# A change to a kernel

A Trainium2 kernel in raw Bass. Each change is traced through the code before it is run; then its result is given, and at the end why.

## The inputs

From the reference program:

~~~python
kernel_name = 'mk_flamingo_gated_d2_seqx_r8_0c19dd'
~~~

The reference program's inputs, by name, type and shape:

~~~text
x: float32 [16, 64, 256]
ctx_1024: float32 [16, 64, 128]
mask_BxS2_bf1: bool [16, 64]
g_xattn: float32 [2]
g_ffn: float32 [2]
L0_xattn_Wq: float32 [256, 2048]
L0_xattn_Wk: float32 [128, 2048]
L0_xattn_Wv: float32 [128, 2048]
L0_xattn_Wo: float32 [2048, 256]
L0_xattn_gq: float32 [128]
L0_xattn_gk: float32 [128]
L0_ffn_weight: float32 [256, 256]
L0_ffn_scale: float32 [256]
L1_xattn_Wq: float32 [256, 2048]
L1_xattn_Wk: float32 [128, 1024]
L1_xattn_Wv: float32 [128, 1024]
L1_xattn_Wo: float32 [2048, 256]
L1_ffn_Wq: float32 [256, 256]
L1_ffn_Wk: float32 [256, 256]
L1_ffn_Wv: float32 [256, 256]
L1_ffn_Wo: float32 [256, 256]
L1_ffn_w_ln1: float32 [256]
L1_ffn_w_ln2: float32 [256]
L1_ffn_Wr: float32 [8, 256]
L1_ffn_Wg: float32 [8, 512, 256]
L1_ffn_Wu: float32 [8, 512, 256]
L1_ffn_Wd: float32 [8, 256, 512]
~~~

## The kernel

This version passes the check below. Parts that the changes do not touch are left out, as marked.

~~~python
from contextlib import ExitStack
import concourse.bass as bass
from concourse import mybir
F32 = mybir.dt.float32
F32R = mybir.dt.float32r
BF16 = mybir.dt.bfloat16
I32 = mybir.dt.int32
U32 = mybir.dt.uint32
U8 = mybir.dt.uint8
ALU = mybir.AluOpType
ACT = mybir.ActivationFunctionType
AX = mybir.AxisListType
# ... lines 13 to 28 left out
def build(nc, a):
    with ExitStack() as ctx:
# ... lines 31 to 92 left out
        wk_raw = reg_b[:, :]
# ... lines 94 to 105 left out
        wk_h, wk_l = w_r[:, 1024:1280], w_r[:, 1280:1536]
# ... lines 107 to 113 left out
        attn_raw = reg_a[:, 2048:4096]
# ... lines 115 to 126 left out
        aw = act_r[:, 4096:8192].rearrange("p (w s n) -> p w s n", w=4, s=2)
        aw_h = aw[:, :, 0, :].rearrange("p w (k n) -> p w k n", k=KC)
        aw_l = aw[:, :, 1, :].rearrange("p w (k n) -> p w k n", k=KC)
# ... lines 130 to 139 left out
        R = psum[4:8]
        def y_tile(t):
            return Y[t // 2][:, DM * (t % 2):DM * (t % 2 + 1)]
        def f(ap):
            return ap.bitcast(F32)
        ld = {n: sem("ld_" + n) for n in (
            "x0", "x1", "ident", "ctx", "ctx_tok", "gqk", "small", "wq0", "wk0", "wv0", "wo0", "wq0_rest", "wk0_rest", "wf",
            "wq1", "wk1", "wv1", "wo1", "attn", "wr", "gu", "dn")}
        stored = sem("stored")
        S = {n: sem(n) for n in (
            "stats", "var_eps", "rstd", "normed", "rms_var", "rms_rstd",
            "xT_mm", "xT_high", "xT_low",
            "halves", "zeroed", "gates", "gqk", "mask_add", "mask_any", "ctx_high", "ctx_low",
            "vo0_mm", "vo0", "m1_mm", "m1", "vo1_mm", "vo1",
            "wf_high", "wf_low", "wf_scaled", "ffn_mm", "ffn_sumsq", "ffn_len0", "ffn_len", "ffn_tanh",
            "aw_high", "aw_low", "qk2_mm", "q2", "k2", "v2_mm", "v2", "vs_mm", "vs_a", "vs_v",
# ... lines 156 to 160 left out
        LAYER = ("wk_low", "proj", "squares", "sumsq", "sumsq_eps", "rnorm", "scaled", "qk_mm", "qk",
                 "scores", "masked", "smax", "sub", "exp", "ssum", "srec0", "srec", "prob",
                 "pt_mm", "pt_a", "pt_v", "av_mm", "ac_high", "ac_low", "o_mm", "w_high", "w_low", "vo_high", "vo_low")
        L0 = {k: sem("a0_" + k) for k in LAYER}
        L1 = {k: sem("a1_" + k) for k in LAYER if k not in ("wk_low", "squares", "sumsq", "sumsq_eps", "rnorm", "scaled", "qk_mm")}
# ... lines 166 to 174 left out
        def xT_half(part, k, hf):
            return part[:, k, HALF * hf:HALF * (hf + 1)]
        block = ctx.enter_context(nc.Block())
        @block.sync
        def _(sp):
            def load(name, dst, src):
                sp.dma_start(dst, src).then_inc(ld[name], 16)
# ... lines 182 to 185 left out
            load("wq0", wq_raw[:, 0:1024], a["wq0"][:, 0:1024])
            load("wk0", wk_raw[:, 0:512], a["wk0"][:, 0:512])
            load("wv0", wv_raw, a["wv0T"])
            load("wo0", wo_raw, a["wo0"])
            load("wq0_rest", wq_raw[:, 1024:4096], a["wq0"][:, 1024:4096])
            load("wk0_rest", wk_raw[:, 512:2048], a["wk0"][:, 512:2048])
# ... lines 192 to 207 left out
            load("attn", attn_raw, a["wattn"])
# ... lines 209 to 218 left out
                sp.wait_ge(S["out_ready"], hf + 1)
                sp.dma_start(ov[:, 4 * hf:4 * hf + 4, :], norm_buf[:, 4 * hf:4 * hf + 4, :]).then_inc(stored, 16)
            sp.wait_ge(stored, 32)
        class Unit:
            def __init__(self, i, c):
                self.i, self.c = i, c
            def at(self, off):
                return Unit(self.i, self.c + off)
            def there(self):
                return not isinstance(self.i, int) or 0 <= 2 * self.i + self.c < UNITS
            def count(self, per, k):
                return self.i * (2 * per) + (self.c * per + k)
            def after_zero(self, per, k):
                return not isinstance(self.i, int) or self.count(per, k) > 0
            def half(self):
                return self.c % 2
            def first(self):
                return isinstance(self.i, int) and 2 * self.i + self.c in (0, 1)
        def step_is(n, k):
# ... lines 238 to 243 stand in the diff
        def pipeline(eng, step, lead):
            if lead == 3:
                step(Unit(-2, 1))
            for i in (-1, 0, 1):
                for c in (0, 1):
                    step(Unit(i, c))
            with eng.Fori(2, PAIRS - 2) as i:
                for c in (0, 1):
                    step(Unit(i, c))
            for i in (PAIRS - 2, PAIRS - 1, PAIRS):
                for c in (0, 1):
                    step(Unit(i, c))
        @block.tensor
        def _(pe):
            def split_mm(out, lh, ll, rh, rl, start, stop):
                pe.matmul(out, lh, rh, start=start, stop=False, skip_group_check=True)
                pe.matmul(out, lh, rl, start=False, stop=False, skip_group_check=True)
                return pe.matmul(out, ll, rh, start=False, stop=stop, skip_group_check=True)
            def x_transposes(norm, halves=(0, 1), banks=R):
                for hf in halves:
                    for k in range(KC):
                        for t in range(4):
                            pe.wait_ge(S["normed"], 8 * norm + 4 * hf + t + 1)
                            ins = pe.transpose(banks[2 * hf + k][:, P * t:P * (t + 1)],
# ... lines 268 to 274 stand in the diff
                    b = 8 * n.half() + 2 * j
                    ins = pe.transpose(bank[:, P * j:P * (j + 1)],
                                       probs[:, b:b + 2, :].rearrange("p b k -> p (b k)"), ident[:, :])
                ins.then_inc(L["pt_mm"], 1)
            def attend(L, n, part, bank):
                pe.wait_ge(L["pt_a"], n.count(1, 1))
                pe.wait_ge(L["pt_v"], n.count(1, 1))
                for jj in range(2):
                    j = 2 * part + jj
                    ins = pe.matmul(bank[:, 256 * jj:256 * (jj + 1)], ctx_tok[:, 4 * n.half() + j, :],
                                    probsT[:, j, :, :].rearrange("p b (h q) -> p h b q", h=2), start=True, stop=True)
                ins.then_inc(L["av_mm"], 1)
            def project_out(L, n, tiles):
                pe.wait_ge(L["ac_low"], n.count(2, 2))
                pe.wait_ge(L["vo_low"], n.i + (n.c // 2 + 1))
                for j in tiles:
                    t = 4 * n.half() + j
                    for hh in range(2):
                        ins = split_mm(y_tile(t), ac_h[:, hh, t, :], ac_l[:, hh, t, :], vo_h[:, hh, :], vo_l[:, hh, :],
                                       start=n.first() and t % 2 == 0 and hh == 0, stop=False)
                if tiles[-1] == 3:
                    ins.then_inc(L["o_mm"], 1)
            def project_qk(u, j, bank):
                t = 4 * u.half() + j
                if j == 0:
                    pe.wait_ge(L0["w_low"], u.i + (u.c // 2 + 1))
                    pe.wait_ge(L0["wk_low"], u.i + (u.c // 2 + 1))
# ... lines 302 to 304 left out
                split_mm(bank[:, 256:512], ctxT_h[:, P * t:P * (t + 1)], ctxT_l[:, P * t:P * (t + 1)],
                         wk_h, wk_l, True, True).then_inc(L0["proj"], 1)
# ... lines 307 to 311 left out
            def vo_product(n, j):
                g = vo_turn(n, j)
                if g is not None:
                    if g == 0:
                        pe.wait_ge(ld["wv0"], 16)
                        pe.wait_ge(ld["wo0"], 16)
# ... lines 318 to 324 left out
            def step0(n):
# ... lines 326 to 341 left out
                    pe.wait_ge(L0["squares"], u2.count(4, 4))
                if n.there():
                    probs_T(L0, n, R[3])
                if um2.there():
                    project_out(L0, um2, (3,))
                if u3.there():
                    if u1.there():
                        pe.wait_ge(L0["sub"], u1.count(1, 1))
                    project_qk(u3, 0, R[0])
                    vo_product(n, 0)
                if n.there():
                    if u2.there():
                        pe.wait_ge(L0["qk"], u2.count(4, 2))
                    elif um.there():
                        pe.wait_ge(L0["ac_low"], um.count(2, 2))
                    attend(L0, n, 0, R[2])
                if u2.there():
                    pe.wait_ge(L0["qk"], u2.count(4, 1))
                    qk_T(u2, 2, R[1])
                if u3.there():
# ... lines 362 to 367 stand in the diff
                if u2.there():
                    if u3.there():
                        pe.wait_ge(L0["squares"], u3.count(4, 1))
                    else:
                        pe.wait_ge(L0["sub"], u1.count(1, 1))
                    qk_T(u2, 3, R[0])
                if um.there():
                    project_out(L0, um, (0,))
                if n.there():
                    if u2.there():
                        pe.wait_ge(L0["qk"], u2.count(4, 3))
                    attend(L0, n, 1, R[1])
                if um.there():
                    project_out(L0, um, (1,))
                if u3.there():
                    if n.there():
                        pe.wait_ge(L0["ac_low"], n.count(2, 1))
                    project_qk(u3, 2, R[2])
                    vo_product(n, 2)
                if um.there():
                    project_out(L0, um, (2,))
                if u3.there():
                    pe.wait_ge(L0["squares"], u3.count(4, 2))
                    project_qk(u3, 3, R[3])
            pe.wait_ge(S["xT_low"], 2)
            pe.wait_ge(S["ctx_low"], 1)
            pe.wait_ge(ld["ctx_tok"], 16)
            pipeline(pe, step0, 3)
            pe.wait_ge(ld["wq1"], 16)
            pe.wait_ge(ld["wk1"], 16)
            def m1_product(g):
                for k in range(KC):
                    for hh in range(2):
                        o = P * (2 * k + hh)
                        w = DM * (2 * g + hh) + P * k
                        ins = pe.matmul(R[g % 4][:, o:o + P], wq_raw[:, w:w + P], wk1T[:, CD * g:CD * (g + 1)],
                                        start=True, stop=True)
                ins.then_inc(S["m1_mm"], 1)
# ... lines 406 to 414 stand in the diff
                    ins = split_mm(y_tile(t), xT_h[:, k, P * t:P * (t + 1)], xT_l[:, k, P * t:P * (t + 1)],
                                   wf_h[:, k, :], wf_l[:, k, :], k == 0, k == KC - 1)
                ins.then_inc(S["ffn_mm"], 1)
            for g in range(4, PAIRS):
                m1_product(g)
            pe.wait_ge(ld["wv1"], 16)
            pe.wait_ge(ld["wo1"], 16)
            for g in range(PAIRS):
                pe.wait_ge(*((S["m1"], g + 5) if g < 4 else (S["vo1"], g - 3)))
                for hh in range(2):
                    h = 2 * g + hh
                    ins = pe.matmul(R[g % 4][:, DM * hh:DM * (hh + 1)], wv1T[:, CD * g:CD * (g + 1)],
# ... lines 427 to 433 stand in the diff
                for k in range(KC):
                    ins = split_mm(bank[:, :], wq_h[:, k, P * hh:P * (hh + 1)], wq_l[:, k, P * hh:P * (hh + 1)],
                                   xT_half(xT_h, k, u.half()), xT_half(xT_l, k, u.half()), k == 0, k == KC - 1)
                ins.then_inc(L1["proj"], 1)
            def step1(n):
                u1, u2, um = n.at(1), n.at(2), n.at(-1)
                B = [R[(2 * n.half() + k) % 4] for k in range(4)]
                if u1.there():
                    pe.wait_ge(L1["qk"], u1.count(2, 2))
                    for j in range(4):
                        for b in range(2):
                            t = 4 * u1.half() + j
                            ins = pe.matmul(B[0][:, 64 * (2 * j + b):64 * (2 * j + b + 1)],
                                            qT_v[:, t, b, :, :].rearrange("p h q -> p (h q)"),
                                            ctxT[:, SQ * (2 * t + b):SQ * (2 * t + b + 1)], start=True, stop=True)
                    ins.then_inc(L1["scores"], 1)
                if u2.there():
                    project_t(u2, 0, B[1])
                if n.there():
                    if um.there():
                        pe.wait_ge(L1["ac_low"], um.count(2, 1))
                    probs_T(L1, n, B[2])
                if um.there():
# ... lines 457 to 462 stand in the diff
                    if u1.there():
                        pe.wait_ge(L1["masked"], u1.count(1, 1))
                    attend(L1, n, 0, B[0])
                    if u2.there():
                        pe.wait_ge(L1["qk"], u2.count(2, 1))
                    attend(L1, n, 1, B[1])
                if um.there():
# ... lines 470 to 480 stand in the diff
                            ins = split_mm(bank[:, :], aw_h[:, w, k, P * oc:P * (oc + 1)],
                                           aw_l[:, w, k, P * oc:P * (oc + 1)],
                                           xT_half(xT_h, k, hf), xT_half(xT_l, k, hf), k == 0, k == KC - 1)
                        ins.then_inc(S["qk2_mm"], 1)
            def self_scores(t):
                pe.wait_ge(S["kexp_v"], t + 1)
                pe.wait_ge(S["kexp_p"], t + 1)
                pe.wait_ge(S["q2"], 2 * (t // 4) + 2)
                if t >= 2:
                    pe.wait_ge(S["s2_sub"], t - 1)
                for oc in range(KC):
                    bank = Y[2 * (t % 2) + oc]
                    pe.matmul(bank[:, :], ident_b[:, :], causal[:, :].unsqueeze(1).broadcast_to([P, 8, SQ]),
                              start=True, stop=False, skip_group_check=True)
                    for b in range(2):
                        c = SQ * (2 * t + b)
                        ins = pe.matmul(bank[64 * b:64 * (b + 1), :], qT2[:, oc, c:c + SQ],
                                        kexp[:, t % 2, b, oc, :], start=False, stop=True, skip_group_check=True)
                ins.then_inc(S["s2_mm"], 1)
            pe.wait_ge(ld["small"], SMALL)
# ... lines 501 to 529 left out
            for t in range(NT + 1):
# ... lines 531 to 550 left out
                if t == NT - 1:
                    pe.wait_ge(S["s2_sub"], NT - 1)
                    x_transposes(4, (0,), Y)
# ... lines 554 to 582 left out
            x_transposes(4, (1,), Y)
# ... lines 584 to 607 left out
        def _(act):
            def copy(out, in_, scale=None):
                if scale is None:
                    return act.activation(out, in_, ACT.Copy)
                return act.activation(out, in_, ACT.Copy, scale=scale)
            def load(name, dst, src):
                act.dma_start(dst, src).then_inc(ld[name], 16)
            def x_high(turn, w=None, halves=(0, 1), banks=R):
                for hf in halves:
                    for k in range(KC):
                        act.wait_ge(S["xT_mm"], 4 * turn + 2 * hf + k + 1)
                        copy(xT_half(xT_h, k, hf), banks[2 * hf + k][:, :],
                             None if w is None else w_ln[:, w, k:k + 1]).then_inc(S["xT_high"], 1)
# ... lines 621 to 623 left out
            act.wait_ge(ld["ctx"], 16)
            copy(ctxT_h, ctxT[:, :]).then_inc(S["ctx_high"], 1)
            def vo_out(n, j):
                g = vo_turn(n, j)
                if g is not None:
                    act.wait_ge(S["vo0_mm"], g + 1)
                    copy(vo0[:, 512 * g:512 * (g + 1)], Y[g % 4][:, :]).then_inc(S["vo0"], 1)
            def vo_high(L, src, n):
                if n.c == 1 and pair_there(n.i):
                    if not isinstance(n.i, int) or n.i > 0:
                        act.wait_ge(L["o_mm"], n.i * 2)
                    copy(vo_h.rearrange("p h n -> p (h n)"), src[:, bass.ds(n.i * 512, 512)]).then_inc(L["vo_high"], 1)
            def split_exp(L, u1):
                act.wait_ge(L["sub"], u1.count(1, 1))
                p = probs[:, 8 * u1.half():8 * u1.half() + 8, :]
                act.activation(p, p, ACT.Exp, scale=float(HD) ** -0.5).then_inc(L["exp"], 1)
            def probs_T(L, n, bank):
                act.wait_ge(L["pt_mm"], n.count(1, 1))
                copy(probsT[0:64, :, 0, :], bank[0:64, :].rearrange("p (j n) -> p j n", j=4)).then_inc(L["pt_a"], 1)
            def attended(L, n, part, bank):
                act.wait_ge(L["av_mm"], n.count(2, part + 1))
                t = 4 * n.half() + 2 * part
# ... lines 646 to 651 stand in the diff
                copy(w_r[:, 0:512], wq_raw[:, bass.ds(j * 512, 512)])
                copy(wk_h, wk_raw[:, bass.ds(j * 256, 256)]).then_inc(L0["w_high"], 1)
            def step0(n):
                u1, u2, u3 = n.at(1), n.at(2), n.at(3)
                def take(j, bank):
                    act.wait_ge(L0["proj"], u3.count(4, j + 1))
                    copy(raw[:, j, :, :].rearrange("p g d -> p (g d)"), bank[:, :])
                    if u3.after_zero(4, j - 1):
                        act.wait_ge(L0["sumsq"], u3.count(4, j - 1))
                    act.activation(squares[:, j % 2, :, :].rearrange("p g d -> p (g d)"), bank[:, :],
                                   ACT.Square, scale=float(HD) ** -0.5).then_inc(L0["squares"], 1)
                def qk_out(j, bank):
                    act.wait_ge(L0["qk_mm"], u2.count(4, j + 1))
                    t = 4 * u2.half() + j
                    for g, dst, scale in ((0, qT_v, gqk[:, 0:1]), (1, kT_v, None)):
                        ins = copy(dst[:, t, :, :, :].rearrange("p b h q -> p h b q"),
                                   bank[:, 256 * g:256 * (g + 1)].rearrange("p (h b q) -> p h b q", h=2, b=2), scale)
                    ins.then_inc(L0["qk"], 1)
                if u2.there():
# ... lines 671 to 678 left out
                vo_out(n, 0)
                vo_high(L0, vo0, n)
                if n.there():
                    attended(L0, n, 0, R[2])
                if u2.there():
                    qk_out(2, R[1])
                if u3.there():
                    take(1, R[3])
                vo_out(n, 1)
                if u2.there():
                    qk_out(3, R[0])
                if n.there():
                    attended(L0, n, 1, R[1])
                if u3.there():
                    take(2, R[2])
                    vo_out(n, 2)
                    take(3, R[3])
                if step_is(n, 3):
                    act.wait_ge(ld["small"], SMALL)
# ... lines 698 to 707 stand in the diff
            copy(w_r[:, 4608:5120], wf_raw).then_inc(S["wf_high"], 1)
            act.wait_ge(L0["vo_low"], PAIRS)
            def m1_out(g):
                act.wait_ge(S["m1_mm"], g + 1)
                copy(m1[:, 512 * g:512 * (g + 1)], R[g % 4][:, :]).then_inc(S["m1"], 1)
            def w_high1(j):
                copy(w_r[:, 0:512], m1[:, bass.ds(j * 512, 512)]).then_inc(L1["w_high"], 1)
            def ffn_tanh(hf):
                act.wait_ge(S["ffn_len"], hf + 1)
                act.activation(tiny[:, 2, 4 * hf:4 * hf + 4], tiny[:, 1, 4 * hf:4 * hf + 4],
                               ACT.Tanh).then_inc(S["ffn_tanh"], 1)
            for g in range(4):
                m1_out(g)
            x_high(1)
            for t in range(NT):
                act.wait_ge(S["ffn_mm"], t // 2 * 2 + 2)
                act.activation(qT[:, DM * t:DM * (t + 1)], y_tile(t), ACT.Square,
                               accum_out=tiny[:, 0, t:t + 1]).then_inc(S["ffn_sumsq"], 1)
                if t == 5:
# ... lines 727 to 740 stand in the diff
                B = [R[(2 * n.half() + k) % 4] for k in range(4)]
                vo_high(L1, vo1, n)
                def t_out(hh, bank):
                    act.wait_ge(L1["proj"], u2.count(2, hh + 1))
                    t = 4 * u2.half()
                    copy(qT_v[:, t:t + 4, :, hh, :].rearrange("p t b q -> p (t b) q"),
                         bank[:, :].rearrange("p (tb q) -> p tb q", q=SQ)).then_inc(L1["qk"], 1)
                if u2.there():
                    t_out(0, B[1])
                if u1.there():
                    split_exp(L1, u1)
                if n.there():
                    probs_T(L1, n, B[2])
                if u2.there():
                    t_out(1, B[3])
                if n.c == 1 and pair_there(n.i + 2):
                    act.wait_ge(L1["proj"], u2.count(2, 2))
                    w_high1(n.i + 2)
# ... lines 759 to 764 stand in the diff
            for hf in range(2):
                for oc in range(KC):
                    act.wait_ge(S["qk2_mm"], 4 * hf + oc + 1)
                    copy(qT2[:, oc, HALF * hf:HALF * (hf + 1)], (Y, R)[hf][oc][:, :]).then_inc(S["q2"], 1)
            def self_exp(t):
                act.wait_ge(S["s2_sub"], t + 1)
                act.activation(probs2[:, t % 2, :], probs2[:, t % 2, :], ACT.Exp,
                               scale=float(AD) ** -0.5).then_inc(S["s2_exp"], 1)
            for g in range(4):
                act.wait_ge(S["v2_mm"], g + 1)
                copy(v_sb[:, 2 * g:2 * g + 2, :].rearrange("p t n -> p (t n)"), R[g][:, :]).then_inc(S["v2"], 1)
                if g == 1:
                    self_exp(0)
            act.wait_ge(S["zeroed"], 3)
            for g in range(4):
                act.wait_ge(S["vs_mm"], g + 1)
                copy(vexp_v[0:64, 4 * g + 1:4 * g + 4:2, :, 0, :], v_parts(R[g])[0:64, :, :, 0, :]).then_inc(S["vs_a"], 1)
            act.wait_ge(ld["gu"], 16)
            act.wait_ge(L1["o_mm"], UNITS)
            for ic in range(IC):
                copy(w_r[:, 512 * ic:512 * (ic + 1)], gu_raw[:, 512 * ic:512 * (ic + 1)]).then_inc(S["gu_high"], 1)
            act.wait_ge(ld["wr"], 16)
            copy(wr_h.rearrange("p k n -> p (k n)"), wr_raw[:, :, :].rearrange("p k n -> p (k n)")).then_inc(S["wr_high"], 1)
            def rms_normed(hf):
                act.wait_ge(S["rstd"], 2 * 4 + hf + 1)
                for t in range(4 * hf, 4 * hf + 4):
                    copy(nb[:, t, :], x1[:, t, :], rstd[:, t:t + 1]).then_inc(S["normed"], 1)
            for t in range(NT + 1):
                if t < NT:
                    act.wait_ge(S["pt2_mm"], t + 1)
                    copy(pt2[t % 2][:, 0:512], R[0][:, :])
                    copy(pt2[t % 2][:, 512:1024], R[1][:, :]).then_inc(S["pt2"], 1)
                if t >= 1:
                    act.wait_ge(S["hT_mm"], t)
                    copy(hT_h[:, t - 1, :, :].rearrange("p k n -> p (k n)"), R[3][:, 0:DM]).then_inc(S["hT_high"], 1)
                if t + 1 < NT:
                    self_exp(t + 1)
                if t < NT:
                    act.wait_ge(S["av2_mm"], t + 1)
                    copy(nb[:, t, :], R[2][:, 0:DM]).then_inc(S["h2"], 1)
                if t == NT - 2:
                    rms_normed(0)
            x_high(4, 1, (0,), Y)
            rms_normed(1)
            def expert_unit(u, splits, between=None):
# ... lines 810 to 814 left out
                def high(ic):
                    act.wait_ge(S["prod"], u.count(4, ic + 1))
                    copy(hx_h[:, u.half(), ic, :], prod_buf[:, ic, :]).then_inc(S["act_high"], 1)
                    if splits:
                        act.wait_ge(S["gu_mm"], u.count(8, 2 * ic + 2))
                        if ic == 0:
                            act.wait_ge(ld["gu"], u.i * 16 + 32)
                        copy(w_r[:, 512 * ic:512 * (ic + 1)], gu_raw[:, 512 * ic:512 * (ic + 1)]).then_inc(S["gu_high"], 1)
                for ic in range(IC):
                    silu(ic)
                    if ic >= 1:
                        high(ic - 1)
                    if ic == 1 and between:
                        between()
                high(IC - 1)
            def down_high(e):
                act.wait_ge(ld["dn"], e * 16 + 16)
                if not isinstance(e, int) or e > 0:
                    act.wait_ge(S["y_mm"], e * 8)
                copy(w_r[:, 4096:5120], dn_raw).then_inc(S["dn_high"], 1)
# ... lines 835 to 837 left out
            expert_unit(Unit(0, 0), False, lambda: x_high(4, 1, (1,), Y))
# ... lines 839 to 848 left out
        def _(dve):
# ... lines 850 to 857 left out
            def normalise(hf, src, dst, scale=rstd):
                for t in range(4 * hf, 4 * hf + 4):
                    dve.tensor_scalar(dst[:, t, :], src[:, t, :], mean_var[:, t, 0:1], scale[:, t:t + 1],
                                      ALU.subtract, ALU.mult).then_inc(S["normed"], 1)
            def x_low(turn, w=None, halves=(0, 1), banks=R):
                for hf in halves:
                    for k in range(KC):
                        dve.wait_ge(S["xT_high"], 4 * turn + 2 * hf + k + 1)
                        bank = banks[2 * hf + k][:, :]
                        if w is None:
                            ins = dve.tensor_tensor(xT_half(xT_l, k, hf), bank, f(xT_half(xT_h, k, hf)), ALU.subtract)
                        else:
                            ins = dve.scalar_tensor_tensor(out=xT_half(xT_l, k, hf), in0=bank, scalar=w_ln[:, w, k:k + 1],
                                                           in1=f(xT_half(xT_h, k, hf)), op0=ALU.mult, op1=ALU.subtract)
# ... lines 872 to 892 left out
            norm_in(0, lambda hf: dve.wait_ge(ld[f"x{hf}"], 16))
            dve.wait_ge(ld["gqk"], 16)
            dve.tensor_tensor(gqk[:, :], gq_gk[:, 0:1], gq_gk[:, 1:2], ALU.mult).then_inc(S["gqk"], 1)
            dve.wait_ge(S["zeroed"], 1)
            def sub_max(L, u1, src):
# ... lines 898 to 900 left out
                dve.tensor_tensor(probs[:, 8 * c:8 * c + 8, :], src,
                                  smax[:, c, :].unsqueeze(2).broadcast_to([P, 8, SQ]), ALU.subtract).then_inc(L["sub"], 1)
# ... lines 903 to 911 left out
            def attended(L, n, part, bank):
                dve.wait_ge(L["ac_high"], n.count(2, part + 1))
                t = 4 * n.half() + 2 * part
                dve.tensor_tensor(ac_l[:, :, t:t + 2, :].rearrange("p h t n -> p t h n"),
                                  bank[:, :].rearrange("p (t h n) -> p t h n", t=2, h=2),
                                  f(ac_h[:, :, t:t + 2, :]).rearrange("p h t n -> p t h n"),
                                  ALU.subtract).then_inc(L["ac_low"], 1)
            def wk_low(j):
                dve.wait_ge(L0["w_high"], j + 1)
                dve.tensor_tensor(wk_l, wk_raw[:, bass.ds(j * 256, 256)], f(wk_h), ALU.subtract).then_inc(L0["wk_low"], 1)
            def step0(n):
                u1, u2, u3 = n.at(1), n.at(2), n.at(3)
                def sum_squares(u, j):
                    dve.wait_ge(L0["squares"], u.count(4, j + 1))
                    dve.tensor_reduce(sumsq[:, j, :], squares[:, j % 2, :, :], AX.X, ALU.add).then_inc(L0["sumsq"], 1)
                def scale(u, j):
                    dve.wait_ge(L0["rnorm"], u.count(2, j // 2 + 1))
                    dve.tensor_tensor(raw[:, j, :, :], raw[:, j, :, :],
                                      rnorm[:, j, :].unsqueeze(2).broadcast_to([P, 4, HD]),
                                      ALU.mult).then_inc(L0["scaled"], 1)
                if u1.there():
                    dve.wait_ge(L0["scores"], u1.count(1, 1))
                    sub_max(L0, u1, R[0][:, :].rearrange("p (b k) -> p b k", b=8))
                if n.c == 1 and pair_there(n.i + 2):
                    wk_low(n.i + 2)
                if n.there():
                    probs_T(L0, n, R[3])
                if u2.there():
                    scale(u2, 2)
                    scale(u2, 3)
                if n.c == 1 and pair_there(n.i):
                    dve.wait_ge(L0["vo_high"], n.i + 1)
                    dve.tensor_tensor(vo_l.rearrange("p h n -> p (h n)"), vo0[:, bass.ds(n.i * 512, 512)],
                                      f(vo_h.rearrange("p h n -> p (h n)")), ALU.subtract).then_inc(L0["vo_low"], 1)
                if u1.there():
                    sum_exp(L0, u1)
                    dve.reciprocal(srec[:, u1.half(), :], ssum[:, u1.half(), :]).then_inc(L0["srec"], 1)
                if u3.there():
                    sum_squares(u3, 0)
                if n.there():
                    attended(L0, n, 0, R[2])
                if u3.there():
                    sum_squares(u3, 1)
                if n.there():
                    attended(L0, n, 1, R[1])
                if u3.there():
# ... lines 958 to 961 left out
                if step_is(n, 3):
                    dve.wait_ge(ld["small"], SMALL)
                    dve.tensor_reduce(mask_any[:, :], mask_u8[:, :].rearrange("p (b k) -> p b k", b=NB), AX.X,
                                      ALU.max).then_inc(S["mask_any"], 1)
                    dve.tensor_scalar(mask_add[:, :, :].rearrange("p b k -> p (b k)"), mask_u8[:, :], 1.0, BIG,
                                      ALU.subtract, ALU.mult).then_inc(S["mask_add"], 1)
# ... lines 968 to 970 left out
            def add_ffn(hf):
# ... lines 972 to 977 left out
                dve.wait_ge(S["ffn_tanh"], hf + 1)
# ... lines 979 to 1014 left out
            for hf in range(2):
                dve.wait_ge(S["rstd"], 2 * 3 + hf + 1)
                for t in range(4 * hf, 4 * hf + 4):
                    ins = dve.tensor_scalar(x1[:, t, :], x_res[:, t, :], mean_var[:, t, 0:1], rstd[:, t:t + 1],
                                            ALU.subtract, ALU.mult)
# ... lines 1020 to 1029 left out
            def self_softmax(t):
# ... lines 1031 to 1039 left out
                for oc in range(KC):
                    ins = dve.tensor_tensor(p[:, 8 * oc:8 * oc + 8, :], scores[oc],
                                            row_max[:, t % 2, 8 * oc:8 * oc + 8].unsqueeze(2).broadcast_to([P, 8, SQ]),
                                            ALU.subtract)
# ... lines 1044 to 1079 left out
            for t in range(NT + 1):
# ... lines 1081 to 1084 left out
                if t >= 1:
                    dve.wait_ge(S["hT_high"], t)
                    dve.tensor_tensor(hT_l[:, t - 1, :, :].rearrange("p k n -> p (k n)"), R[3][:, 0:DM],
                                      f(hT_h[:, t - 1, :, :].rearrange("p k n -> p (k n)")),
                                      ALU.subtract).then_inc(S["hT_low"], 1)
# ... lines 1090 to 1094 left out
            dve.tensor_tensor(wr_l, wr_raw[:, :, :], f(wr_h), ALU.subtract).then_inc(S["wr_low"], 1)
            x_low(4, 1, (0,), Y)
            self_add(NT - 1)
            def top_two():
# ... lines 1099 to 1109 left out
                dve.tensor_tensor(tiny[:, 0, :], top8[:, :, 1], top8[:, :, 0], ALU.subtract).then_inc(S["top_gap"], 1)
# ... lines 1111 to 1122 left out
            def products(u, between=None):
# ... lines 1124 to 1130 left out
                def low(ic):
                    dve.wait_ge(S["act_high"], u.count(4, ic + 1))
                    dve.tensor_tensor(hx_l[:, u.half(), ic, :], prod_buf[:, ic, :], f(hx_h[:, u.half(), ic, :]),
                                      ALU.subtract).then_inc(S["act_low"], 1)
                for ic in range(IC):
                    product(ic)
                    if ic >= 1:
                        low(ic - 1)
                    if ic == 1 and between:
                        between()
                low(IC - 1)
# ... lines 1142 to 1160 left out
            products(Unit(NE - 1, 1))
            add_expert(Unit(NE - 1, 0))
            add_expert(Unit(NE - 1, 1))
            dve.wait_ge(S["y_added"], 4 * UNITS)
            for hf in range(2):
                for t in range(4 * hf, 4 * hf + 4):
                    ins = dve.scalar_tensor_tensor(out=nb[:, t, :], in0=x1[:, t, :], scalar=tgates[:, 3:4],
                                                   in1=x_res[:, t, :], op0=ALU.mult, op1=ALU.add)
                ins.then_inc(S["out_ready"], 1)
        @block.gpsimd
        def _(pool):
            def rstd_of(k, halves=(0, 1)):
                for hf in halves:
                    s = slice(4 * hf, 4 * hf + 4)
                    pool.wait_ge(S["stats"], 2 * k + hf + 1)
                    pool.tensor_scalar(var_eps[:, s], mean_var[:, s, 1], EPS, None, ALU.add).then_inc(S["var_eps"], 1)
                    pool.wait_ge(S["var_eps"], 2 * k + hf + 1)
                    pool.tensor_tensor(rstd[:, s], var_eps[:, s], neg_half[:, 0:4], ALU.pow).then_inc(S["rstd"], 1)
            pool.memset(neg_half[:, :], -0.5)
# ... lines 1180 to 1188 stand in the diff
                p = probs[:, 8 * c:8 * c + 8, :]
                pool.tensor_tensor(p, p, srec[:, c, :].unsqueeze(2).broadcast_to([P, 8, SQ]),
                                   ALU.mult).then_inc(L["prob"], 1)
            def vo_low(L, src, n):
                if n.c == 1 and pair_there(n.i):
                    pool.wait_ge(L["vo_high"], n.i + 1)
                    pool.tensor_tensor(vo_l.rearrange("p h n -> p (h n)"), src[:, bass.ds(n.i * 512, 512)],
                                       f(vo_h.rearrange("p h n -> p (h n)")), ALU.subtract).then_inc(L["vo_low"], 1)
            def w_low0(j):
                pool.wait_ge(L0["w_high"], j + 1)
                pool.tensor_tensor(w_r[:, 512:1024], wq_raw[:, bass.ds(j * 512, 512)], f(w_r[:, 0:512]),
                                   ALU.subtract).then_inc(L0["w_low"], 1)
            def step0(n):
                u1, u3 = n.at(1), n.at(3)
                def norms(j):
                    pool.wait_ge(L0["sumsq"], u3.count(4, j + 2))
                    pool.tensor_tensor(sumsq_eps[:, j:j + 2, :].rearrange("p j g -> p (j g)"),
                                       sumsq[:, j:j + 2, :].rearrange("p j g -> p (j g)"), eps8[:, :],
                                       ALU.add).then_inc(L0["sumsq_eps"], 1)
                    pool.wait_ge(L0["sumsq_eps"], u3.count(2, j // 2 + 1))
                    pool.tensor_tensor(rnorm[:, j:j + 2, :].rearrange("p j g -> p (j g)"),
                                       sumsq_eps[:, j:j + 2, :].rearrange("p j g -> p (j g)"), neg_half[:, 0:8],
                                       ALU.pow).then_inc(L0["rnorm"], 1)
                if u1.there():
                    probabilities(L0, u1)
                if u3.there():
                    norms(0)
                if n.c == 0 and pair_there(n.i + 2):
                    w_low0(n.i + 2)
                if u3.there():
                    norms(2)
            w_low0(0)
            pool.memset(probsT[:, :, :, :], 0.0).then_inc(S["zeroed"], 1)
            pipeline(pool, step0, 3)
            def w_low1(j):
                pool.wait_ge(L1["w_high"], j + 1)
                pool.tensor_tensor(w_r[:, 512:1024], m1[:, bass.ds(j * 512, 512)], f(w_r[:, 0:512]),
                                   ALU.subtract).then_inc(L1["w_low"], 1)
            pool.wait_ge(ld["wf"], 16)
# ... lines 1228 to 1245 stand in the diff
                if u1.there():
# ... lines 1247 to 1252 stand in the diff
            for hf in range(2):
                s = slice(4 * hf, 4 * hf + 4)
                pool.wait_ge(S["stats"], 2 * 3 + hf + 1)
                pool.tensor_scalar(rms_var[:, s], mean_var[:, s, 1], 1.0 + EPS, EPS * EPS, ALU.mult,
                                   ALU.add).then_inc(S["rms_var"], 1)
                pool.wait_ge(S["rms_var"], hf + 1)
                pool.tensor_tensor(rms_rstd[:, s], rms_var[:, s], neg_half[:, 0:4], ALU.pow).then_inc(S["rms_rstd"], 1)
            rstd_of(3)
            def key_blocks(t):
                if t % 4 == 0:
                    pool.wait_ge(S["k2"], 2 * (t // 4) + 2)
                if t >= 2:
                    pool.wait_ge(S["s2_mm"], t - 1)
                for oc in range(KC):
                    c = SQ * (2 * t + 1)
                    ins = pool.tensor_tensor(kexp[:, t % 2, 1, oc, :].rearrange("p (h k) -> p h k", h=8),
                                             kT2[:, oc, c:c + SQ].unsqueeze(1).broadcast_to([P, 8, SQ]),
                                             head_mask[:, :].unsqueeze(2).broadcast_to([P, 8, SQ]), ALU.mult)
                ins.then_inc(S["kexp_p"], 1)
# ... lines 1272 to 1276 left out
            def gate_up_low(j, ic):
                pool.wait_ge(S["gu_high"], j * IC + (ic + 1))
                s = slice(512 * ic, 512 * (ic + 1))
                pool.tensor_tensor(w_r[:, 2048 + 512 * ic:2048 + 512 * (ic + 1)], gu_raw[:, s], f(w_r[:, s]),
                                   ALU.subtract).then_inc(S["gu_low"], 1)
            def down_low(e):
                pool.wait_ge(S["dn_high"], e + 1)
                pool.tensor_tensor(w_r[:, 5120:6144], dn_raw, f(w_r[:, 4096:5120]), ALU.subtract).then_inc(S["dn_low"], 1)
# ... lines 1285 to 1288 left out
            for t in range(NT - 1):
# ... lines 1290 to 1294 left out
                if t == 5:
                    rstd_of(4, (0,))
            rstd_of(4, (1,))
# ... lines 1298 to 1302 left out
def kernel(x, ctx_1024, mask_BxS2_bf1, g_xattn, g_ffn, L0_xattn_Wq, L0_xattn_Wk, L0_xattn_Wv, L0_xattn_Wo,
# ... lines 1304 to 1324 left out
    data = {
# ... lines 1326 to 1328 left out
        "wq0": rows(L0_xattn_Wq, 2).reshape(128, 2, 8, 256).transpose(0, 2, 1, 3).reshape(128, 4096),
        "wk0": arr(L0_xattn_Wk), "wv0T": inner_first(L0_xattn_Wv, 16).reshape(128, 2048),
# ... lines 1331 to 1356 left out
~~~

## The check

Each version is built for the chip and then run in the instruction-level simulator with its race detector on. The run must end, and the outputs must be finite and agree with the reference within bounds. A version can fail by a data race, a semaphore race, a deadlock, NaN or inf, wrong values, a read of memory that it has not written, or a refusal by the build. The simulator fills memory that was never written with NaN and refuses most reads of bytes that still belong to an earlier tile.

## Change 1, to the kernel above

~~~diff
--- before.py
+++ after.py
@@ -238,6 +238,12 @@
             return isinstance(n.i, int) and 2 * n.i + n.c == k
         def pair_there(j):
             return not isinstance(j, int) or 0 <= j < PAIRS
+        def aw_part(n):
+            part = {2: 0, 3: 1}.get(2 * n.i + n.c) if isinstance(n.i, int) else None
+            if part is None:
+                return None
+            w = slice(2 * part, 2 * part + 2)
+            return part, aw[:, w, 0, :], aw[:, w, 1, :], attn_raw.rearrange("p (w n) -> p w n", w=4)[:, w, :]
         def vo_turn(n, j):
             g = 3 * (2 * n.i + n.c + 2) + j if isinstance(n.i, int) else -1
             return g if j < 3 and 0 <= g < PAIRS else None
@@ -268,7 +274,7 @@
                                                nb[:, 4 * hf + t, P * k:P * (k + 1)], ident[:, :])
                         ins.then_inc(S["xT_mm"], 1)
             pe.wait_ge(ld["ident"], 16)
-            x_transposes(0)
+            x_transposes(0, (0,))
             def probs_T(L, n, bank):
                 pe.wait_ge(L["prob"], n.count(1, 1))
                 for j in range(4):
@@ -362,6 +368,7 @@
                     if n.there():
                         pe.wait_ge(L0["pt_v"], n.count(1, 1))
                     if step_is(n, -3):
+                        x_transposes(0, (1,))
                         pe.wait_ge(S["xT_low"], 4)
                     project_qk(u3, 1, R[3])
                     vo_product(n, 1)
@@ -406,9 +413,11 @@
             for g in range(4):
                 m1_product(g)
             pe.wait_ge(S["m1"], 4)
-            x_transposes(1)
+            x_transposes(1, (0,))
             pe.wait_ge(S["wf_low"], 1)
             for t in range(NT):
+                if t == 2:
+                    x_transposes(1, (1,))
                 if t % 4 == 0:
                     pe.wait_ge(S["xT_low"], 4 + 2 * (t // 4) + 2)
                 for k in range(KC):
@@ -427,7 +436,7 @@
                                     wo_raw[:, DM * h:DM * (h + 1)], start=True, stop=True)
                 ins.then_inc(S["vo1_mm"], 1)
             pe.wait_ge(S["vo1"], PAIRS)
-            x_transposes(2)
+            x_transposes(2, (0,))
             def project_t(u, hh, bank):
                 if hh == 0:
                     pe.wait_ge(L1["w_low"], u.i + (u.c // 2 + 1))
@@ -457,6 +466,7 @@
                     project_out(L1, um, (0, 1))
                 if u2.there():
                     if step_is(n, -2):
+                        x_transposes(2, (1,))
                         pe.wait_ge(S["xT_low"], 12)
                     project_t(u2, 1, B[3])
                 if n.there():
@@ -470,11 +480,13 @@
                     project_out(L1, um, (2, 3))
             pe.wait_ge(S["xT_low"], 10)
             pipeline(pe, step1, 2)
-            x_transposes(3)
-            pe.wait_ge(S["aw_low"], 1)
+            x_transposes(3, (0,))
+            pe.wait_ge(S["aw_low"], 2)
             for hf in range(2):
                 pe.wait_ge(S["xT_low"], 12 + 2 * hf + 2)
                 for w in range(2):
+                    if hf == 0 and w == 1:
+                        x_transposes(3, (1,))
                     for oc in range(KC):
                         bank = (Y, R)[hf][2 * w + oc]
                         for k in range(KC):
@@ -646,6 +658,9 @@
                 copy(ac_h[:, :, t:t + 2, :].rearrange("p h t n -> p t h n"),
                      bank[:, :].rearrange("p (t h n) -> p t h n", t=2, h=2)).then_inc(L["ac_high"], 1)
             def w_high0(j):
+                if isinstance(j, int) and j == 0:
+                    act.wait_ge(ld["wq0"], 16)
+                    act.wait_ge(ld["wk0"], 16)
                 if isinstance(j, int) and j == 2:
                     act.wait_ge(ld["wq0_rest"], 16)
                     act.wait_ge(ld["wk0_rest"], 16)
@@ -698,10 +713,9 @@
                     act.activation(tgates[:, :], gates[:, :], ACT.Tanh).then_inc(S["gates"], 1)
                 if n.c == 0 and pair_there(n.i + 2):
                     w_high0(n.i + 2)
-            act.wait_ge(ld["wq0"], 16)
-            act.wait_ge(ld["wk0"], 16)
+            x_high(0, halves=(0,))
             w_high0(0)
-            x_high(0)
+            x_high(0, halves=(1,))
             act.wait_ge(S["gqk"], 1)
             pipeline(act, step0, 3)
             act.wait_ge(S["wf_scaled"], 1)
@@ -727,14 +741,11 @@
                     ffn_tanh(0)
             for g in range(4, PAIRS):
                 m1_out(g)
-                if g == 4:
-                    ffn_tanh(1)
             w_high1(0)
+            ffn_tanh(1)
             for g in range(PAIRS):
                 act.wait_ge(S["vo1_mm"], g + 1)
                 copy(vo1[:, 512 * g:512 * (g + 1)], R[g % 4][:, :]).then_inc(S["vo1"], 1)
-            act.wait_ge(ld["attn"], 16)
-            copy(aw[:, :, 0, :], attn_raw.rearrange("p (w n) -> p w n", w=4)).then_inc(S["aw_high"], 1)
             x_high(2)
             def step1(n):
                 u1, u2, um = n.at(1), n.at(2), n.at(-1)
@@ -759,6 +770,10 @@
                 if n.there():
                     attended(L1, n, 0, B[0])
                     attended(L1, n, 1, B[1])
+                if aw_part(n):
+                    part, high, _, raw_w = aw_part(n)
+                    act.wait_ge(ld["attn"], 16)
+                    copy(high, raw_w).then_inc(S["aw_high"], 1)
             act.wait_ge(S["vo1"], PAIRS)
             pipeline(act, step1, 2)
             x_high(3, 0)
@@ -1180,9 +1195,10 @@
             pool.memset(eps8[:, :], EPS)
             pool.memset(pos_half[:, :], 0.5).then_inc(S["halves"], 1)
             pool.wait_ge(S["halves"], 1)
-            rstd_of(0)
+            rstd_of(0, (0,))
             pool.wait_ge(S["ctx_high"], 1)
             pool.tensor_tensor(ctxT_l, ctxT[:, :], f(ctxT_h), ALU.subtract).then_inc(S["ctx_low"], 1)
+            rstd_of(0, (1,))
             def probabilities(L, u1):
                 c = u1.half()
                 pool.wait_ge(L["srec"], u1.count(1, 1))
@@ -1228,18 +1244,16 @@
             wf_k = wf_raw.rearrange("p (k n) -> p k n", k=KC)
             pool.tensor_tensor(wf_k, wf_k, ffn_scale[:, :].unsqueeze(1).broadcast_to([P, KC, DM]),
                                ALU.mult).then_inc(S["wf_scaled"], 1)
-            rstd_of(1)
+            rstd_of(1, (0,))
             pool.wait_ge(S["wf_high"], 1)
             pool.tensor_tensor(w_r[:, 5120:5632], wf_raw, f(w_r[:, 4608:5120]), ALU.subtract).then_inc(S["wf_low"], 1)
+            rstd_of(1, (1,))
             for hf in range(2):
                 s = slice(4 * hf, 4 * hf + 4)
                 pool.wait_ge(S["ffn_sumsq"], 4 * hf + 4)
                 pool.tensor_tensor(tiny[:, 3, s], tiny[:, 0, s], pos_half[:, 0:4], ALU.pow).then_inc(S["ffn_len0"], 1)
             w_low1(0)
             rstd_of(2)
-            pool.wait_ge(S["aw_high"], 1)
-            pool.tensor_tensor(aw[:, :, 1, :], attn_raw.rearrange("p (w n) -> p w n", w=4), f(aw[:, :, 0, :]),
-                               ALU.subtract).then_inc(S["aw_low"], 1)
             def step1(n):
                 u1 = n.at(1)
                 vo_low(L1, vo1, n)
@@ -1247,6 +1261,10 @@
                     probabilities(L1, u1)
                 if n.c == 1 and pair_there(n.i + 2):
                     w_low1(n.i + 2)
+                if aw_part(n):
+                    part, high, low, raw_w = aw_part(n)
+                    pool.wait_ge(S["aw_high"], part + 1)
+                    pool.tensor_tensor(low, raw_w, f(high), ALU.subtract).then_inc(S["aw_low"], 1)
             pipeline(pool, step1, 2)
             pool.memset(reg_d[:, 0:2048], 0.0).then_inc(S["zeroed"], 1)
             pool.memset(reg_d[:, 2048:4096], 0.0).then_inc(S["zeroed"], 1)
~~~

### Trace

1. Hunks in order.
 - New `aw_part(n)`: slices of `aw` (act_r 4096:8192) and `attn_raw` (reg_a 2048:4096).
 - PE turn 0: half 1 of the transposes moves into step0 at n=-3 (R[2], R[3], `xT_mm`).
 - PE turn 1: half 1 moves to t == 2 of the ffn loop.
 - PE turn 2: half 1 moves into step1 at n=-2.
 - PE turn 3: half 1 moves between w=0 and w=1 of hf=0; the `aw_low` wait goes from 1 to 2.
 - ACT: loads waited inside `w_high0(0)`; `x_high(0)` split around it; `ffn_tanh(1)` later; the `aw` high copy is cut in two inside step1.
 - Pool: `rstd_of(0)` and `rstd_of(1)` split around `ctx_low` and `wf_low`; the `aw` low subtraction is cut in two inside step1.

2. `aw_part` shapes. `aw` is 4096 columns as w=4, s=2, n=512. Part 0 takes w 0:2 and part 1 takes w 2:4, so `aw[:, w, 0, :]` is [128, 2, 512]. `attn_raw` is 2048 columns as w=4, n=512, and its slice has the same shape. With lead 2 the integer units before the Fori are i=-1,0,1, so 2i+c = 2 and 3 both occur outside the Fori, once each. In the Fori `n.i` is not an int and gives None. Engines and memory are those of the earlier whole copy. Both parts are made.

3. Turn 0 on PE. `x_transposes(0, (0,))` needs `normed` 1..4 and raises `xT_mm` to 2. ACT `x_high(0, halves=(0,))` waits for 1 and 2, giving `xT_high` 2. PE then waits `xT_low` 2 and `ctx_low` 1. Can Pool supply `ctx_low`? It waits `ctx_high`, which ACT issues earlier with no Pool dependence. Pool then does `rstd_of(0, (1,))`, needing `stats` 2 from DVE, which precedes any use of the transposes. That closes.

4. Step n=-3 is Unit(-2,1), u3 is unit 0. `project_qk(u3, 0, R[0])` waits `w_low` >= -2+3 = 1 and `wk_low` >= 1. `w_low0(0)` on Pool waits `w_high` 1, which ACT issues after half 0 and before half 1. `wk_low(0)` on DVE also needs only `w_high` 1. Could DVE sit in half 1 of `x_low(0)`, waiting `xT_high` 3, ahead of `wk_low(0)`? Then PE would never reach the half 1 transposes. The DVE lines 968 to 970 that set this order are left out. The old ACT order was `w_high0(0)` then `x_high(0)`, which agrees with `wk_low(0)` first, but the printed lines do not decide it.

5. Banks in turn 0. Half 0 used R[0], R[1]; project 0 rewrites R[0] after `xT_low` 2. Half 1 writes R[2], R[3], untouched before. `pe.wait_ge(S["xT_low"], 4)` follows before `project_qk(u3, 1, R[3])`. `vo_product` at n=-3 has g=-3, -2 and -1, so nothing. The PSUM readers are closed by these waits.

6. ACT loads. `w_high0(0)` now waits `wq0` and `wk0` itself, both full 16. Later calls for j=1 follow in the same queue, and j=2 has its own waits. No read loses its wait.

7. Turn 1. Half 0 goes to R[0], R[1] after `m1` 4. t=0 waits `xT_low` 4+2 = 6 and `wf_low` 1. Pool gives `wf_low` after `rstd_of(1, (0,))`, and ACT's `wf_high` needs only `wf_scaled`, earlier on Pool. At t=2, half 1 writes R[2], R[3], also free since `m1` 4. t=4 waits `xT_low` 8. Does t=0,1 overwrite Y still being read? They write Y[0], tiles 0 and 1, which belong to half 0 whose `normed` 9..12 were waited. Y[1], Y[2] and Y[3] come after `normed` 16. ACT sits in `x_high(1)` until `xT_mm` 8, and PE reaches that without any `ffn_sumsq`. m1 products 4..7 reuse R only after `xT_low` 8.

8. `ffn_tanh(1)` now waits `ffn_len` 2 after m1_out(7) and `w_high1(0)`. Pool raises `ffn_len0` from `ffn_sumsq` 8, all issued in the earlier ACT loop, before `w_low1(0)`. PE needs `m1` 8 at g=3, already given. No loop forms.

9. Turn 2. Half 0 follows `vo1` PAIRS, then `xT_low` 10. At n=-2, Unit(-1,0), B is R[0]..R[3]. `project_t(u2, 0, B[1])` waits `w_low` >= -1+2 = 1, which Pool gives before `rstd_of(2)`. It reads half 0 of xT, and `x_high(2)` writes half 1 later: disjoint columns. Half 1 then writes R[2], R[3], and `xT_low` 12 precedes `project_t(u2, 1, B[3])`. ACT is in `x_high(2)` for `xT_mm` 12, and PE needs nothing from ACT's step1 before it. First project_out comes later, so Y is safe.

10. Turn 3. Half 0 needs `normed` 25..28, then w=0 writes Y[0], Y[1] (tiles 0..3). The half 1 transposes need `normed` 32 before w=1 writes Y[2], Y[3] (tiles 4..7). Is w=0 safe against half 1 of the layer output? Those tiles lie in Y[2], Y[3], so yes. The hf=1 group writes R after `xT_low` 16.

11. `aw` in step1. At n=2 Pool ends by waiting `aw_high` 1; ACT reaches its copy after `attended(2)`, needing PE attend(2) and `prob` of unit 2, which Pool made at n=1. PE's project_t(4) needs `w_low` 1+2 = 3, made by Pool at n=1. At n=3, `attended(3)` needs `prob` made at Pool's n=2 before its aw wait, and `w_high1(3)` precedes ACT's aw copy. No cycle. PE waits `aw_low` 2, covering both parts and the later v products.

12. Lifetime. The `aw` bytes were already reserved from before step1, so writing later meets no other owner. `attn_raw` is now read until n=3. Could a later load overwrite it behind `aw_low` 1? SP lines 209 to 218 are left out, so the printed lines show no such load.

13. Forecast: every printed wait closes. The riskiest new access is the w=0 write of Y[0], Y[1] before half 1 is normalised, closed by `normed` 28 and the tile map `Y[t // 2]`. Residual risks are the unseen DVE order of step 4 (a hang) and the unseen loads of step 12 (a race). The version is expected to pass.

Verdict before the run: it passes the check (chance of passing: 75 in 100).

### Result

The version deadlocked.

~~~text
DeadlockException: Deadlock detected!
simulate(): machine quiescent with 57 timeline(s) still parked — deadlock:
  core 0 I-133: parked on SemWait { wait: SyncWait { sync_type: semaphore, id: 201, ant_name: Some("a0_wk_low"), wait_mode: sem_ge_imm, wait_value: Some(1), wait_reg: None }, receive_overhead_ns: 29 }
~~~

## Trying a fix

Step 4 named this hang. I-133 is parked on `a0_wk_low` >= 1, PE's wait in `project_qk(u3, 0, R[0])`; DVE likely stands in `x_low(0)` for half 1, before `wk_low(0)`. Half 1's transposes must precede that wait, so PE's move suffices.

~~~diff
--- before.py
+++ after.py
@@ -369,5 +369,4 @@
                         pe.wait_ge(L0["pt_v"], n.count(1, 1))
                     if step_is(n, -3):
-                        x_transposes(0, (1,))
                         pe.wait_ge(S["xT_low"], 4)
                     project_qk(u3, 1, R[3])
@@ -400,4 +399,5 @@
             pe.wait_ge(S["ctx_low"], 1)
             pe.wait_ge(ld["ctx_tok"], 16)
+            x_transposes(0, (1,))
             pipeline(pe, step0, 3)
             pe.wait_ge(ld["wq1"], 16)
~~~

PE now raises `xT_mm` to 4 before it waits for `wk_low`, so ACT and DVE can finish half 1. `normed` 8 needs Pool's `rstd_of(0, (1,))`, which comes after `ctx_low` and needs no projection. R[2] and R[3] are unused until then, and `xT_low` 4 still guards R[3]. Turns 1 to 3 show no like cycle in the printed lines. A left-out load behind `aw_low` 1 could still race with part 1. Chance of passing: 77 in 100.

The patched version passed the check.

The run confirms that this hang is gone and shows no race or wrong value; the patched version was not run on a chip. The patch cures the fault. It gives up issuing unit 0's first projection ahead of half 1's turn 0 transposes. "Half 1's transposes must precede that wait" holds only while `wk_low(0)` follows `x_low(0)` on DVE; issuing it between the halves is another place, untried. The message names no engine.

## Why change 1 failed

The rule comes from the code: each engine issues its instructions in program order, so a wait blocks everything after it on that engine. Before the change, `x_transposes(0)` ran whole before PE entered the pipeline, so DVE could always finish `x_low` and go on. The change put half 1's transposes behind PE's wait for `wk_low` 1. DVE reaches `wk_low(0)` only after `x_low` of half 1, which waits for ACT's `x_high` of half 1, and that waits for those same transposes.

A chip would hang too: the Trainium skill's page on debugging hangs lists an unsatisfiable set of semaphore waits as a cause.

The trace in hindsight. Step 4 asked the right question, then left it open: "but the printed lines do not decide it". They do.

The printed code calls `wk_low` inside DVE's step0, first at Unit(-2, 1). In the passing kernel that same step goes on to `sum_squares(u3, 1)`, which needs `squares` 2 and so the second projection. PE guards that projection with `pe.wait_ge(S["xT_low"], 4)`. The step0 lines up to that call are printed and hold no `x_low`. Both halves of `x_low` must therefore precede the pipeline, and with it `wk_low(0)`.

The step also took ACT's old order, `w_high0(0)` then `x_high(0)`, as agreeing with `wk_low(0)` first; it says nothing about DVE's order.

Step 13's "every printed wait closes" is false for this wait. Its worry over loads left out of print, raised in step 12, did not show as a race in the run of the patched version.

To carry over. When work on one engine moves behind a wait, find the instruction that raises that semaphore and check whether its engine must first pass a wait fed by the moved work, directly or through other engines. If the order on that engine is not printed, derive it from what the passing version needs in order to finish.
